# First graph-convolution layer: the Wg0 product on plain fp32 operands instead of a three-pass fp32r split, with startup semaphores renumbered and optional stage-list overrides

A Trainium2 kernel in raw Bass, reviewed for correctness before it was run.

## The reference

~~~python
import numpy as np
import jax
import jax.numpy as jnp
def _softmax(x, axis=-1):
    return jax.nn.softmax(x, axis=axis)
def _gelu(x):
    return jax.nn.gelu(x, approximate=True)
def _silu(x):
    return jax.nn.silu(x)
def _sigmoid(x):
    return jax.nn.sigmoid(x)
def _layernorm(x, axis=-1, eps=1e-05):
    m = jnp.mean(x, axis=axis, keepdims=True)
    v = jnp.var(x, axis=axis, keepdims=True)
    return (x - m) / jnp.sqrt(v + eps)
def _scatter_add(tgt, idx, src, axis=0):
    return tgt.at[idx].add(src)
def _segment_sum(src, seg, n):
    return jax.ops.segment_sum(src, seg, n)
kernel_name = 'mk_adj_resnorm_d2_adj_r2_0a1044'
def setup_inputs(seed: int=0):
    np.random.seed(seed)
    _w = jnp.asarray
    def _rec_inputs():
        import jax
        import jax.numpy as jnp
        _gk = jax.random.key(seed)
        x = -0.000125 + 0.9999 * jax.random.normal(jax.random.fold_in(_gk, 1), (128, 128, 128), jnp.float32)
        _w = (1.0 + jnp.arange(128, dtype=jnp.float32)) ** (-0.5)
        _w = _w / _w.mean()
        _pij = jnp.clip(0.03125 * _w[:, None] * _w[None, :], 0.0, 1.0)
        _a = jax.random.uniform(jax.random.fold_in(_gk, 2), (128, 128)) < _pij
        _a = jnp.logical_or(_a, jnp.swapaxes(_a, -1, -2))
        _a = jnp.logical_or(_a, jnp.eye(128, dtype=bool))
        _af = _a.astype(jnp.float32)
        _af = _af * jax.random.uniform(jax.random.fold_in(_gk, 3), (128, 128), jnp.float32, 0.05, 0.000488281)
        adj = _af
        return (x, adj)
    x, adj = _rec_inputs()
    def _L0_gnn_setup():
        import jax, jax.numpy as jnp
        import numpy as np
        B, T, D, H = (64, 1024, 128, 128)
        MAX_SKIP = 4
        def _lstm_last(Wih, Whh, bih, bhh, xs):
            N, _, Hd = xs.shape
            bias = bih + bhh
            def step(carry, x_t):
                h, c = carry
                g = x_t @ Wih.T + h @ Whh.T + bias
                i, f, gg, o = jnp.split(g, 4, axis=-1)
                c = jax.nn.sigmoid(f) * c + jax.nn.sigmoid(i) * jnp.tanh(gg)
                h = jax.nn.sigmoid(o) * jnp.tanh(c)
                return ((h, c), None)
            init = (jnp.zeros((N, Hd), xs.dtype), jnp.zeros((N, Hd), xs.dtype))
            (h_last, _), _ = jax.lax.scan(step, init, jnp.swapaxes(xs, 0, 1))
            return h_last
        key = jax.random.key(seed)
        ks = jax.random.split(key, 8)
        s = 0.05
        x = jax.random.normal(ks[0], (B, T, D), jnp.float32)
        adj = jax.random.uniform(ks[1], (T, T), jnp.float32) / T
        Wg0 = jax.random.normal(ks[2], (D, H), jnp.float32) * s
        bg0 = jnp.zeros((H,), jnp.float32)
        Wg1 = jax.random.normal(ks[3], (H, H), jnp.float32) * s
        bg1 = jnp.zeros((H,), jnp.float32)
        Wih = jax.random.normal(ks[4], (MAX_SKIP, 4 * H, H), jnp.float32) * s
        Whh = jax.random.normal(ks[5], (MAX_SKIP, 4 * H, H), jnp.float32) * s
        bih = jax.random.normal(ks[6], (MAX_SKIP, 4 * H), jnp.float32) * s
        bhh = jax.random.normal(ks[7], (MAX_SKIP, 4 * H), jnp.float32) * s
        return dict(x=x, adj=adj, Wg0=Wg0, bg0=bg0, Wg1=Wg1, bg1=bg1, Wih=Wih, Whh=Whh, bih=bih, bhh=bhh)
    _L0_gnn_all = _L0_gnn_setup()
    _L0_gnn_in = {k: v for k, v in _L0_gnn_all.items() if k in ('Wg0', 'bg0', 'Wg1', 'bg1', 'Wih', 'Whh', 'bih', 'bhh')}
    del _L0_gnn_all
    def _L1_gnn_setup():
        import jax, jax.numpy as jnp
        import numpy as np
        B, J, F_IN, F_OUT = (8192, 17, 128, 128)
        key = jax.random.key(seed)
        k1, k2, k3, k4 = jax.random.split(key, 4)
        gain = 1.414
        bound = gain * np.sqrt(6.0 / (F_IN + F_OUT))
        W = jax.random.uniform(k2, (3, F_IN, F_OUT), dtype=jnp.float32, minval=-bound, maxval=bound)
        stdv = 1.0 / np.sqrt(F_OUT)
        bias = jax.random.uniform(k4, (F_OUT,), dtype=jnp.float32, minval=-stdv, maxval=stdv)
        return {'x': jax.random.normal(k1, (B, J, F_IN), dtype=jnp.float32), 'W': W, 'adj': jax.random.uniform(k3, (J, J), dtype=jnp.float32), 'bias': bias}
    _L1_gnn_all = _L1_gnn_setup()
    _L1_gnn_in = {k: v for k, v in _L1_gnn_all.items() if k in ('W', 'bias')}
    del _L1_gnn_all
    return {'x': x, 'adj': adj, 'L0_gnn_Wg0': _L0_gnn_in['Wg0'], 'L0_gnn_bg0': _L0_gnn_in['bg0'], 'L0_gnn_Wg1': _L0_gnn_in['Wg1'], 'L0_gnn_bg1': _L0_gnn_in['bg1'], 'L0_gnn_Wih': _L0_gnn_in['Wih'], 'L0_gnn_Whh': _L0_gnn_in['Whh'], 'L0_gnn_bih': _L0_gnn_in['bih'], 'L0_gnn_bhh': _L0_gnn_in['bhh'], 'L1_gnn_W': _L1_gnn_in['W'], 'L1_gnn_bias': _L1_gnn_in['bias']}
def reference(x, adj, L0_gnn_Wg0, L0_gnn_bg0, L0_gnn_Wg1, L0_gnn_bg1, L0_gnn_Wih, L0_gnn_Whh, L0_gnn_bih, L0_gnn_bhh, L1_gnn_W, L1_gnn_bias):
    import jax
    import jax.numpy as jnp
    def _L0_gnn_ref(x, adj, Wg0, bg0, Wg1, bg1, Wih, Whh, bih, bhh):
        import jax, jax.numpy as jnp
        import numpy as np
        B, T, D, H = (64, 1024, 128, 128)
        MAX_SKIP = 4
        def _lstm_last(Wih, Whh, bih, bhh, xs):
            N, _, Hd = xs.shape
            bias = bih + bhh
            def step(carry, x_t):
                h, c = carry
                g = x_t @ Wih.T + h @ Whh.T + bias
                i, f, gg, o = jnp.split(g, 4, axis=-1)
                c = jax.nn.sigmoid(f) * c + jax.nn.sigmoid(i) * jnp.tanh(gg)
                h = jax.nn.sigmoid(o) * jnp.tanh(c)
                return ((h, c), None)
            init = (jnp.zeros((N, Hd), xs.dtype), jnp.zeros((N, Hd), xs.dtype))
            (h_last, _), _ = jax.lax.scan(step, init, jnp.swapaxes(xs, 0, 1))
            return h_last
        h = jax.nn.relu(jnp.einsum('ts,bsh->bth', adj, x @ Wg0 + bg0))
        h = jax.nn.relu(jnp.einsum('ts,bsh->bth', adj, h @ Wg1 + bg1))
        Bv, Tv, Hd = h.shape
        for p in range(1, MAX_SKIP + 1):
            nw = Tv // p
            wins = h[:, :nw * p, :].reshape(Bv * nw, p, Hd)
            last = _lstm_last(Wih[p - 1], Whh[p - 1], bih[p - 1], bhh[p - 1], wins)
            idx = jnp.arange(nw) * p + (p - 1)
            h = h.at[:, idx, :].set(last.reshape(Bv, nw, Hd))
        return h
    def _L1_gnn_ref(x, W, adj, bias):
        import jax, jax.numpy as jnp
        import numpy as np
        B, J, F_IN, F_OUT = (8192, 17, 128, 128)
        adj_0 = jnp.diag(jnp.diagonal(adj))
        adj_1 = jnp.triu(adj, k=1)
        adj_2 = jnp.tril(adj, k=-1)
        h = jnp.einsum('bjf,kfo->kbjo', x, W)
        out = jnp.einsum('ij,bjo->bio', adj_0, h[0]) + jnp.einsum('ij,bjo->bio', adj_1, h[1]) + jnp.einsum('ij,bjo->bio', adj_2, h[2])
        return out + bias[None, None, :]
    x = _layernorm(x + _L0_gnn_ref(x, adj, L0_gnn_Wg0, L0_gnn_bg0, L0_gnn_Wg1, L0_gnn_bg1, L0_gnn_Wih, L0_gnn_Whh, L0_gnn_bih, L0_gnn_bhh), axis=-1)
    x = _layernorm(x + _L1_gnn_ref(x, L1_gnn_W, adj, L1_gnn_bias), axis=-1)
    return x
_drawn_inputs = setup_inputs
def setup_inputs(seed=0):
    import zlib
    import numpy as np
    out = dict(_drawn_inputs(seed))
    spreads = {'L0_gnn_bg0': (0.0, 0.8), 'L0_gnn_bg1': (0.0, 0.8)}
    factors = {'L0_gnn_Wg0': 8.0,
     'L0_gnn_Wg1': 8.0,
     'L0_gnn_Wih': 8.0,
     'L0_gnn_Whh': 8.0,
     'L0_gnn_bih': 2.76,
     'L0_gnn_bhh': 2.811}
    for name, (base, spread) in spreads.items():
        noise = np.random.default_rng([zlib.crc32(name.encode()), seed]).standard_normal(out[name].shape)
        drawn = base * np.exp(spread * noise) if base else spread * noise
        out[name] = jnp.asarray(drawn.astype(out[name].dtype))
    for name, factor in factors.items():
        out[name] = (out[name] * factor).astype(out[name].dtype)
    return out
~~~

## The kernel before

This version passed the check below.

Parts that the change does not touch are left out, as marked.

~~~python
import concourse.bass as bass
from concourse import mybir
from contextlib import ExitStack
B, T, D = 128, 128, 128
LEVELS = 4
CB = 16
CHUNKS = B // CB
CT = CB * T
STREAMS = 2
SB = CB // STREAMS
BANK = 512
WSCALE = 64.0
EPS = 1e-5
GI, GF, GG, GO = range(4)
def lstm(p, s, stream, *between):
    stream, part = stream if p == 1 else (stream, 0)
    return [("L", p, s, stream, part), *between, ("H", p, s, stream, part)]
def gate_list(stage):
    return (GG, GI, GO) if stage[2] == 0 else (GG, GI, GF, GO)
GCN_STAGES = ("gZ", "gH1", "gY", "gH2", "egZ", "egH1", "egY", "egH2", "loadx")
LSTM_STAGES = ("L", "H", "loadr", "pad")
TURN = (
# ... lines 23 to 32 left out
    + lstm(3, 1, 1, ("bias", 0, 8)) + [("K", 12, 4), ("eK", 12, 4)]
    + lstm(3, 2, 0, ("bias", 8, 8)) + [("O", 0, 4), ("eO", 0, 4)]
    + lstm(3, 2, 1, ("stats2", 0, 4)) + [("O", 4, 4), ("eO", 4, 4), ("pad",)]
    + lstm(4, 0, 0, ("stats2", 4, 4)) + [("O", 8, 4), ("eO", 8, 4)]
    + lstm(4, 0, 1, ("stats2", 8, 4)) + [("O", 12, 4), ("eO", 12, 4)]
    + lstm(4, 1, 0, ("stats2", 12, 4)) + [("var2", 0, 16)] + lstm(4, 1, 1) + [("shift2", 0, 16), ("gH2",), ("egH2",)]
    + lstm(4, 2, 0, ("apply2", 0, 2)) + [("apply2", 2, 2)] + lstm(4, 2, 1, ("apply2", 4, 2)) + [("apply2", 6, 2)]
    + lstm(4, 3, 0, ("apply2", 8, 2)) + [("apply2", 10, 2)]
    + lstm(4, 3, 1, ("apply2", 12, 2)) + [("apply2", 14, 2), ("store", 0, 16)])
def body(gcn, post, load=True):
    return [s for s in TURN if s[0] in LSTM_STAGES or (gcn if s[0] in GCN_STAGES else post)
            if load or s[0] != "loadx"]
PROLOGUE = [("loadx",), ("gZ",), ("egZ",), ("loadx",), ("gH1",), ("egH1",), ("w1",), ("gY",), ("egY",), ("gH2",),
            ("egH2",), ("pad",)]
def epilogue():
    first = [[("eT", b, 8), ("stats1", b, 4), ("stats1", b + 4, 4), ("var1", b, 8)] for b in (0, 8)]
    second = [[("shift1", b, 8)] + [st for c in (b, b + 4) for st in
              (("apply1", c, 2), ("applyd1", c + 2, 2), ("split", c, 4), ("K", c, 4), ("eK", c, 4))] for b in (0, 8)]
    third = [[("bias", b, 8)] + [st for c in (b, b + 4) for st in (("O", c, 4), ("eO", c, 4), ("stats2", c, 4))]
             + [("var2", b, 8)] for b in (0, 8)]
    fourth = [[("shift2", b, 8)] + [st for c in (b, b + 4) for st in (("apply2", c, 2), ("applyd2", c + 2, 2))]
              + [("store", b, 8)] for b in (0, 8)]
    return ([("T", 0, 8), ("T", 8, 8)] + first[0] + first[1] + second[0] + second[1]
            + third[0] + third[1] + fourth[0] + fourth[1])
EPILOGUE = epilogue()
BANKS = {"gZ": 4, "gH1": 4, "gY": 4, "gH2": 4, "T": None, "K": 4, "O": None, "L": None}
def aligned(stage):
    return stage[0] != "L" and banks_of(stage) > 1
def banks_of(stage):
    kind = stage[0]
    return BANKS[kind] or (len(gate_list(stage)) if kind == "L" else stage[2] * T // BANK)
ADDS = {
    "loadx": {"xg_loaded0": 16, "xg_loaded1": 16},
    "loadr": {"xr_loaded": 16},
    "gZ": {"for_act": 2},
    "egZ": {"z_hi_ready": 2, "z_ready": 2},
    "gH1": {"for_dve": 2},
    "egH1": {"h1_ready": 2},
    "gY": {"for_dve": 2},
    "egY": {"y_ready": 2},
    "gH2": {"for_act": 2},
    "egH2": {"h2_hi_ready": 2, "h2_ready": 2},
    "T": {"for_dve": 1},
    "eT": {"u_ready": 1},
    "K": {"for_act": 1},
# ... lines 78 to 100 left out
READ_BY = {"gZ": "z_ready", "gH1": "h1_ready", "gY": "y_ready", "gH2": "h2_ready", "T": "u_ready",
           "K": "zk_ready", "O": "v_ready", "L": "acts"}
DONE = {"split": "parts_ready", "hi": "hi_ready", "lo": "parts_ready", "pbias": "r_pool",
# ... lines 104 to 111 left out
NAMES = sorted({n for a in ADDS.values() for n in a} | set(adds(("L", 1, 1, 0, 0))))
class Segment:
    def __init__(self, stages, turns, chunk, before):
        self.stages, self.turns, self.chunk = stages, turns, chunk
        self.start = before.end() if before else dict.fromkeys(NAMES, 0)
# ... lines 117 to 161 left out
        if turn:
            return [self.read(*self.users[bank][turn - 1])]
        waits = {}
        for seg in ([self.before] if self.before else []) + ([self] if self.turns > 1 else []):
            for name, short in seg.last_reads(bank).items():
                waits[name] = min(short, waits.get(name, short))
        return [(name, self.start[name] - short) for name, short in sorted(waits.items())]
def make_segments():
    segs = [Segment(PROLOGUE, 1, -1, None)]
    for stages, turns in ((body(True, False), 1), (body(True, True), CHUNKS - 3), (body(True, True, False), 1),
                          (body(False, True), 1), (EPILOGUE, 1)):
        chunk = sum(seg.turns for seg in segs) - 1
        segs.append(Segment(stages, turns, chunk, segs[-1]))
    return segs
def build(nc, x, adj_t, w_ih, w_hh, b_ih, b_hh, wg0, bg0, wg1, bg1, w_l1, b_l1, out):
    fp32, fp32r, fp16 = mybir.dt.float32, mybir.dt.float32r, mybir.dt.float16
    ALU, ACT = mybir.AluOpType, mybir.ActivationFunctionType
    segments = make_segments()
    ctx = ExitStack()
    with ctx:
        def sb(name, shape, dt=fp32):
            return ctx.enter_context(nc.sbuf_tensor(name, shape, dt))
        def sem(name):
            return ctx.enter_context(nc.semaphore(name))
        adj_sb = sb("adj_sb", [T, T])
        adj3 = sb("adj3", [T, 3, T])
        adj3_hi = sb("adj3_hi", [T, 3, T], fp32r)
        adj3_lo = sb("adj3_lo", [T, 3, T], fp32r)
        wg0_sb = sb("wg0_sb", [D, D])
        wg0_hi = sb("wg0_hi", [D, D], fp32r)
        wg0_lo = sb("wg0_lo", [D, D], fp32r)
        wg1_sb = sb("wg1_sb", [D, D])
        wl1_sb = sb("wl1_sb", [D, 3, D])
        wih_sb = sb("wih_sb", [D, LEVELS, 4, D])
        whh_sb = sb("whh_sb", [D, LEVELS - 1, 4, D])
        w1_hi = sb("w1_hi", [D, 4, D], fp32r)
        w1_lo = sb("w1_lo", [D, 4, D], fp32r)
        wih_hi = sb("wih_hi", [D, LEVELS - 1, 4, D], fp16)
        wih_lo = sb("wih_lo", [D, LEVELS - 1, 4, D], fp16)
        whh_hi = sb("whh_hi", [D, LEVELS - 1, 4, D], fp16)
# ... lines 202 to 206 left out
        bg1_rows = sb("bg1_rows", [T, D])
        bl1_rows = sb("bl1_rows", [T, D])
        bias1 = sb("bias1", [D, T])
        neg_bias1 = sb("neg_bias1", [D, T])
        bias2 = sb("bias2", [T, D])
        ident = sb("ident", [D, D], fp16)
        minus_half = sb("minus_half", [T, CB])
        xg = sb("xg", [T, CB, D])
        xr = sb("xr", [T, CB, D])
        z_hi = sb("z_hi", [D, CB, T], fp32r)
        h1 = sb("h1", [D, CB, T])
        y = sb("y", [T, CB, D])
        h2_hi = sb("h2_hi", [D, CB, T], fp32r)
        h2_lo = sb("h2_lo", [D, CB, T], fp32r)
        h_hi = sb("h_hi", [D, CB, T], fp16)
        h_lo = sb("h_lo", [D, CB, T], fp16)
        u = sb("u", [T, CB, D])
        xn = sb("xn", [T, CB, D])
        xn_hi = sb("xn_hi", [T, CB, D], fp32r)
        xn_lo = sb("xn_lo", [T, CB, D], fp32r)
        z_lo = xn_lo
        zk = sb("zk", [D, CB, 3, T])
        v = sb("v", [T, CB, D])
        stats = sb("stats", [T, CB, 6])
        mean = sb("mean", [T, CB])
        diff = sb("diff", [T, CB])
        var = sb("var", [T, CB])
        rstd = [sb(f"rstd{norm}", [T, CB]) for norm in (1, 2)]
        shift = [sb(f"shift{norm}", [T, CB]) for norm in (1, 2)]
        gate = [[sb(f"gate{n}_{g}", [D, BANK]) for g in range(4)] for n in range(2)]
# ... lines 237 to 241 left out
        ps = ctx.enter_context(nc.psum_tensor("ps", [128, 8, BANK], fp32))
        S = {name: sem(name) for name in NAMES}
# ... lines 244 to 254 left out
        bias_made = sem("bias_made")
        def value(seg, n, name, k=None):
            at = seg.start[name] if k is None else seg.through[k][name]
            return at if n is None else n * seg.per_turn[name] + at
# ... lines 259 to 266 left out
        def sums(seg, k, nb):
            bank = seg.banks[k][0]
            return ps[:, bank:bank + nb * T // BANK, :].rearrange("t q (b d) -> t (q b) d", d=D)
        def pair(seg, k, half=0):
            bank = seg.banks[k][2 * half]
            return ps[:, bank:bank + 2, :].rearrange("d q (b t) -> d (q b) t", t=T)
# ... lines 273 to 281 left out
        SPLIT_AT = {("L", 1, 0, 1, 0): 2, ("L", 2, 0, 0, 0): 3, ("L", 3, 0, 0, 0): 4}
# ... lines 283 to 304 left out
        def _(sp):
# ... lines 306 to 327 left out
            for half in range(2):
                sp.dma_start(xg[:, half * SB:(half + 1) * SB, :], x[:, half * SB:(half + 1) * SB, :]
                             ).then_inc(S[f"xg_loaded{half}"], 16)
                if half == 0:
                    for dst, src in ((wg0_sb[:, :], wg0), (wg1_sb[:, :], wg1), (bg1_rows[:, :], bg1)):
                        sp.dma_start(dst, src).then_inc(w_loaded, 16)
            for dst, src in ((wih_sb[:, 0, :, :], w_ih[:, 0, :, :]), (bih_sb[:, :, :], b_ih), (bhh_sb[:, :, :], b_hh)):
                sp.dma_start(dst, src).then_inc(level1_loaded, 16)
# ... lines 336 to 341 left out
            walk(sp, run, segments[1:])
            sp.wait_ge(S["stored"], segments[-1].end()["stored"])
        W_LOADS, LEVEL1_LOADS, LEVEL_LOADS, POST_LOADS = 3 * 16, 3 * 16, 2 * 16, 2 * 16
        @block.gpsimd
        def _(pool):
# ... lines 347 to 356 left out
            def run(seg, n, k, stage):
                if stage[0] in ("var1", "var2"):
                    pool.wait_ge(S["var_ready"], value(seg, n, "var_ready", k))
                    some = slice(stage[1], stage[1] + stage[2])
                    nc.gpsimd.tensor_tensor(out=rstd[int(stage[0][-1]) - 1][:, some], in0=var[:, some],
                                            in1=minus_half[:, some],
                                            op=ALU.pow).then_inc(S["rstd_ready"], 1)
                elif stage[0] == "pbias":
# ... lines 365 to 367 left out
                    nc.gpsimd.tensor_tensor(out=xn[:, b0:b0 + nb, :], in0=xn[:, b0:b0 + nb, :],
                                            in1=bl1_rows[:, :].unsqueeze(1).broadcast_to([T, nb, D]),
                                            op=ALU.add).then_inc(S["r_pool"], 1)
            pool.wait_ge(masks_made, 6)
            walk(pool, run, segments)
        @block.scalar
        def _(act):
            def run(seg, n, k, stage):
                kind = stage[0]
                if seg is segments[1] and stage in SPLIT_AT:
                    act.wait_ge(lstm_loaded[SPLIT_AT[stage] - 2], LEVEL_LOADS)
                    for w, hi, lo in weight_parts(SPLIT_AT[stage]):
                        nc.scalar.activation(hi, w, ACT.Copy, scale=WSCALE).then_inc(hi_made, 1)
                if kind in ("egZ", "egH2", "eK"):
                    products = value(seg, n, "for_act", seg.stages.index((kind[1:], *stage[1:])))
                    for half in range(2):
                        if kind != "eK":
                            act.wait_ge(S["for_act"], products - 1 + half)
                        elif half == 0:
                            act.wait_ge(S["for_act"], products)
                        if kind == "egZ":
                            nc.scalar.activation(z_hi[:, half * SB:(half + 1) * SB, :], pair(seg, seg.stages.index((kind[1:],)), half),
                                                 ACT.Copy).then_inc(S["z_hi_ready"], 1)
                        elif kind == "egH2":
                            nc.scalar.activation(h2_hi[:, half * SB:(half + 1) * SB, :], pair(seg, seg.stages.index((kind[1:],)), half),
                                                 ACT.Relu).then_inc(S["h2_hi_ready"], 1)
                        else:
                            b0, bank = stage[1] + 2 * half, seg.banks[seg.stages.index(("K", *stage[1:]))][2 * half]
                            nc.scalar.activation(zk[:, b0:b0 + 2, :, :].rearrange("d b k t -> d b (k t)"),
                                                 ps[:, bank:bank + 2, 0:3 * T], ACT.Copy).then_inc(S["zk_ready"], 1)
                elif kind == "L":
                    _, p, s, stream, part = stage
                    unit, w = lstm_index(seg, k) % 2, windows(stage)
                    gates = gate_list(stage)
                    if not (seg.start["h_done"] == 0 and lstm_index(seg, k) < 2):
                        act.wait_ge(S["h_done"], unit_done(seg, n, k, 2))
                    ready = value(seg, n, "gates", k)
                    for j, g in enumerate(gates):
                        act.wait_ge(S["gates"], ready - len(gates) + 1 + j)
                        nc.scalar.activation(gate[unit][g][:, 0:w], ps[:, seg.banks[k][j], 0:w],
                                             ACT.Tanh if g == GG else ACT.Sigmoid,
                                             bias=gate_bias[:, p - 1, g:g + 1],
                                             scale=1.0 if p == 1 else 1.0 / WSCALE).then_inc(S["acts"], 1)
                elif kind == "H":
                    unit, w = lstm_index(seg, k) % 2, windows(stage)
                    act.wait_ge(S["c_ready"], value(seg, n, "c_ready", k))
                    nc.scalar.activation(tanh_c[unit][:, 0:w], cell[unit][:, 0:w],
                                         ACT.Tanh).then_inc(S["tanhc"], 1)
                elif kind in ("apply1", "apply2"):
# ... lines 417 to 419 left out
                    for other, at in made(seg, n, k, b0, nb, f"shift{norm + 1}"):
                        act.wait_ge(S[other], at)
                    for b in range(b0, b0 + nb):
                        last = nc.scalar.activation(dst[:, b, :], src[:, b, :], ACT.Identity,
                                                    bias=shift[norm][:, b:b + 1],
                                                    scale=rstd[norm][:, b:b + 1])
                    last.then_inc(S[name], 1)
                elif kind == "hi":
                    b0, nb = stage[1:]
                    for other, at in made(seg, n, k, b0, nb, "apply1", "applyd1"):
                        act.wait_ge(S[other], at)
                    nc.scalar.activation(xn_hi[:, b0:b0 + nb, :], xn[:, b0:b0 + nb, :],
                                         ACT.Copy).then_inc(S["hi_ready"], 1)
            walk(act, run, segments[:1])
            act.wait_ge(split_done, 3)
            walk(act, run, segments[1:])
        @block.vector
        def _(dve):
            dve.wait_ge(bias_ps, 1)
            nc.vector.tensor_copy(bias1[:, :], ps[:, 6, 0:T]).then_inc(bias_made, 1)
            nc.vector.tensor_scalar(neg_bias1[:, :], ps[:, 6, 0:T], -1.0, None, ALU.mult).then_inc(bias_made, 1)
            def split(src, hi, lo, count):
                nc.vector.tensor_copy(hi, src).then_inc(split_done, 1)
                dve.wait_ge(split_done, count)
                nc.vector.tensor_tensor(out=lo, in0=src, in1=hi.bitcast(fp32), op=ALU.subtract).then_inc(split_done, 1)
            dve.wait_ge(w_loaded, W_LOADS)
            split(wg0_sb[:, :], wg0_hi[:, :], wg0_lo[:, :], 1)
            dve.wait_ge(bias_ps, 2)
            nc.vector.tensor_tensor(out=bias2[:, :], in0=ps[:, 7, 0:D], in1=bg1_rows[:, :],
                                    op=ALU.add).then_inc(bias_made, 1)
            def low_weights(p):
                dve.wait_ge(hi_made, 2 * (p - 1))
                for w, hi, lo in weight_parts(p):
                    nc.vector.scalar_tensor_tensor(out=lo, in0=w, scalar=WSCALE, in1=hi, op0=ALU.mult,
                                                   op1=ALU.subtract).then_inc(lo_made, 1)
            def variances(seg, n, k, b0, nb):
                base = value(seg, n, "dve_order", k) - 5
                count = [0]
                def link(ins, wait=True):
                    count[0] += 1
                    ins.then_inc(S["dve_order"], 1)
                    if wait:
                        dve.wait_ge(S["dve_order"], base + count[0])
                dve.wait_ge(S["stats_ready"], value(seg, n, "stats_ready", k))
                even, odd, in_even, in_odd = (stats[:, b0:b0 + nb, field] for field in (1, 4, 2, 5))
                d, m, q = (t[:, b0:b0 + nb] for t in (diff, mean, var))
# ... lines 466 to 470 left out
                nc.vector.scalar_tensor_tensor(out=q, in0=d, scalar=0.25, in1=q,
                                               op0=ALU.mult, op1=ALU.add).then_inc(S["var_ready"], 1)
            def run(seg, n, k, stage):
                kind = stage[0]
                if seg is segments[1] and stage in SPLIT_AT:
                    low_weights(SPLIT_AT[stage])
                if seg is segments[1] and stage == ("L", 4, 0, 0, 0):
                    dve.wait_ge(masks_made, 6)
                    flat = "s k t -> s (k t)"
                    split(adj3[:, :, :].rearrange(flat), adj3_hi[:, :, :].rearrange(flat),
                          adj3_lo[:, :, :].rearrange(flat), 6)
                    dve.wait_ge(post_loaded, POST_LOADS)
                if kind == "w1":
                    dve.wait_ge(level1_loaded, LEVEL1_LOADS)
                    nc.vector.tensor_tensor(out=gate_bias[:, :, :], in0=bih_sb[:, :, :], in1=bhh_sb[:, :, :],
                                            op=ALU.add).then_inc(split_done, 1)
                    split(wih_sb[:, 0, :, :].rearrange("k g n -> k (g n)"), w1_hi[:, :, :].rearrange("k g n -> k (g n)"),
                          w1_lo[:, :, :].rearrange("k g n -> k (g n)"), 4)
                if kind in ("egZ", "egH1", "egY", "egH2", "eT", "eO"):
                    made_by = seg.stages.index((kind[1:], *stage[1:]))
                    products = value(seg, n, "for_dve", made_by)
                if kind == "egY" and seg is segments[0]:
                    dve.wait_ge(bias_made, 3)
                if kind in ("egH1", "egY"):
                    dst, tile, op, name = ((h1, neg_bias1, ALU.max, "h1_ready") if kind == "egH1" else
                                           (y, bias2, ALU.add, "y_ready"))
                    for half in range(2):
                        dve.wait_ge(S["for_dve"], products - 1 + half)
                        nc.vector.tensor_tensor(out=dst[:, half * SB:(half + 1) * SB, :],
                                                in0=pair(seg, made_by, half),
                                                in1=tile[:, :].unsqueeze(1).broadcast_to([128, SB, 128]),
                                                op=op).then_inc(S[name], 1)
                elif kind == "egZ":
                    for half in range(2):
                        dve.wait_ge(S["z_hi_ready"], value(seg, n, "z_hi_ready", k) - 1 + half)
                        some = slice(half * SB, (half + 1) * SB)
                        nc.vector.tensor_tensor(out=z_lo[:, some, :], in0=pair(seg, made_by, half),
                                                in1=z_hi[:, some, :].bitcast(fp32),
                                                op=ALU.subtract).then_inc(S["z_ready"], 1)
                elif kind == "egH2":
                    for half in range(2):
                        dve.wait_ge(S["h2_hi_ready"], value(seg, n, "h2_hi_ready", k) - 1 + half)
                        some = slice(half * SB, (half + 1) * SB)
                        nc.vector.scalar_tensor_tensor(out=h2_lo[:, some, :], in0=pair(seg, made_by, half), scalar=0.0,
                                                       in1=h2_hi[:, some, :].bitcast(fp32), op0=ALU.max,
                                                       op1=ALU.subtract).then_inc(S["h2_ready"], 1)
                elif kind == "eT":
                    b0, nb = stage[1:]
                    dve.wait_ge(S["for_dve"], products)
                    dve.wait_ge(S["xr_loaded"], value(seg, n, "xr_loaded"))
                    nc.vector.tensor_tensor(out=u[:, b0:b0 + nb, :], in0=sums(seg, made_by, nb),
                                            in1=xr[:, b0:b0 + nb, :], op=ALU.add).then_inc(S["u_ready"], 1)
                elif kind == "eO":
                    b0, nb = stage[1:]
# ... lines 525 to 527 left out
                    if seg.start["out_ready"] or n is not None:
                        dve.wait_ge(S["stored"], value(seg, n, "stored"))
                    nc.vector.tensor_tensor(out=v[:, b0:b0 + nb, :], in0=sums(seg, made_by, nb),
                                            in1=xn[:, b0:b0 + nb, :], op=ALU.add).then_inc(S["v_ready"], 1)
                elif kind in ("stats1", "stats2"):
                    b0, nb = stage[1:]
                    for name, at in made(seg, n, k, b0, nb, "eT" if kind == "stats1" else "eO"):
                        dve.wait_ge(S[name], at)
                    for b in range(b0, b0 + nb):
                        last = nc.vector.bn_stats(stats[:, b, :], (u if kind == "stats1" else v)[:, b, :])
                    last.then_inc(S["stats_ready"], 1)
                elif kind in ("var1", "var2"):
                    variances(seg, n, k, *stage[1:])
                elif kind in ("shift1", "shift2"):
                    norm, some = int(kind[-1]) - 1, slice(stage[1], stage[1] + stage[2])
                    at = max(j for j in range(k) if seg.stages[j][0] == f"var{norm + 1}"
                             and seg.stages[j][1:] == stage[1:])
                    dve.wait_ge(S["rstd_ready"], value(seg, n, "rstd_ready", at))
                    nc.vector.scalar_tensor_tensor(out=shift[norm][:, some], in0=mean[:, some], scalar=-0.5,
                                                   in1=rstd[norm][:, some],
                                                   op0=ALU.mult, op1=ALU.mult).then_inc(S["shift_ready"], 1)
                elif kind in ("applyd1", "applyd2"):
# ... lines 550 to 554 left out
                    for b in range(b0, b0 + nb):
                        last = nc.vector.tensor_scalar(dst[:, b, :], src[:, b, :], rstd[norm][:, b:b + 1],
                                                       shift[norm][:, b:b + 1], ALU.mult, ALU.add)
                    last.then_inc(S[DONE[kind]], 1)
                elif kind == "split":
                    b0, nb = stage[1:]
                    for name, at in made(seg, n, k, b0, nb, "apply1", "applyd1"):
                        dve.wait_ge(S[name], at)
                    some = slice(b0, b0 + nb)
                    nc.vector.tensor_copy(xn_hi[:, some, :], xn[:, some, :]).then_inc(S["dve_order"], 1)
                    dve.wait_ge(S["dve_order"], value(seg, n, "dve_order", k))
                    nc.vector.tensor_tensor(out=xn_lo[:, some, :], in0=xn[:, some, :],
                                            in1=xn_hi[:, some, :].bitcast(fp32),
# ... lines 568 to 576 left out
                elif kind == "bias":
# ... lines 578 to 580 left out
                    nc.vector.tensor_tensor(out=xn[:, b0:b0 + nb, :], in0=xn[:, b0:b0 + nb, :],
                                            in1=bl1_rows[:, :].unsqueeze(1).broadcast_to([T, nb, D]),
                                            op=ALU.add).then_inc(S["r_ready"], 1)
                elif kind in ("L", "H"):
                    _, p, s, stream, part = stage
# ... lines 586 to 597 left out
                    else:
# ... lines 599 to 602 left out
                        dve.wait_ge(S["dve_order"], order)
                        nc.vector.tensor_tensor(out=c, in0=c, in1=g_[GG], op=ALU.add).then_inc(S["c_ready"], 1)
                    if kind == "L":
                        return
# ... lines 607 to 611 left out
                    dve.wait_ge(S["acts"], acts)
                    dve.wait_ge(S["tanhc"], value(seg, n, "tanhc", k))
                    nc.vector.tensor_tensor(out=h, in0=g_[GO], in1=tc, op=ALU.mult).then_inc(S["dve_order"], 1)
                    dve.wait_ge(S["dve_order"], order - 1)
                    h = shaped(h_new[unit], stage)
                    nc.vector.tensor_copy(hi, h).then_inc(S["dve_order"], 1)
                    dve.wait_ge(S["dve_order"], order)
                    nc.vector.tensor_tensor(out=lo, in0=h, in1=hi, op=ALU.subtract).then_inc(S["h_done"], 1)
            walk(dve, run, segments)
        @block.tensor
        def _(pe):
            pe.wait_ge(adj_loaded, 16)
            pe.wait_ge(bg0_loaded, 16)
            nc.tensor.matmul(ps[:, 6, 0:T], bg0_rows[:, :], adj_sb[:, :], start=True, stop=True).then_inc(bias_ps, 1)
            def free(seg, n, k, j, count=1):
                waits = {}
# ... lines 628 to 630 left out
                for name, at in waits.items():
                    pe.wait_ge(S[name], at if n is None else n * seg.per_turn[name] + at)
            def run(seg, n, k, stage):
                kind = stage[0]
                if kind not in BANKS:
                    return
                if seg is segments[1] and kind == "L" and stage[1] > 1 and stage[2:4] == (0, 0):
                    pe.wait_ge(lo_made, 2 * (stage[1] - 1))
                if seg is segments[2] and k == 0:
                    pe.wait_ge(post_loaded, POST_LOADS)
                    pe.wait_ge(split_done, 7)
                    pe.wait_ge(masks_made, 3)
                if kind == "gZ":
                    for half in range(2):
                        if seg is segments[0] and half == 1:
                            pe.wait_ge(w_loaded, W_LOADS)
                            pe.wait_ge(bias_made, 2)
                            nc.tensor.matmul(ps[:, 7, 0:D], bias1[:, :], wg1_sb[:, :], start=True,
                                             stop=True).then_inc(bias_ps, 1)
                        name = f"xg_loaded{half}"
                        pe.wait_ge(S[name], value(seg, n, name, k))
                        free(seg, n, k, 2 * half, 2)
                        for j in range(SB):
                            last = nc.tensor.matmul(pair(seg, k, half)[:, j, :], xg[:, half * SB + j, :],
                                                    adj_sb[:, :], start=True, stop=True)
                        last.then_inc(S["for_act"], 1)
                elif kind == "gH1":
                    if seg is segments[0]:
                        pe.wait_ge(bias_made, 3)
                        pe.wait_ge(split_done, 2)
                    for half in range(2):
                        free(seg, n, k, 2 * half, 2)
                        pe.wait_ge(S["z_ready"], value(seg, n, "z_ready", seg.stages.index(("egZ",))) - 1 + half)
                        for q in (2 * half, 2 * half + 1):
                            o, some = ps[:, seg.banks[k][q], :], slice(4 * q, 4 * q + 4)
                            nc.tensor.matmul(o, wg0_hi[:, :], z_hi[:, some, :], start=True, stop=False)
                            nc.tensor.matmul(o, wg0_hi[:, :], z_lo[:, some, :], start=False, stop=False)
                            last = nc.tensor.matmul(o, wg0_lo[:, :], z_hi[:, some, :], start=False, stop=True)
                        last.then_inc(S["for_dve"], 1)
                elif kind == "gY":
                    for half in range(2):
                        free(seg, n, k, 2 * half, 2)
                        pe.wait_ge(S["h1_ready"], value(seg, n, "h1_ready", seg.stages.index(("egH1",))) - 1 + half)
                        for j in range(SB):
                            last = nc.tensor.matmul(pair(seg, k, half)[:, j, :], h1[:, half * SB + j, :],
                                                    wg1_sb[:, :], start=True, stop=True)
                        last.then_inc(S["for_dve"], 1)
                elif kind == "gH2":
                    for half in range(2):
                        free(seg, n, k, 2 * half, 2)
                        pe.wait_ge(S["y_ready"], value(seg, n, "y_ready", seg.stages.index(("egY",))) - 1 + half)
                        for j in range(SB):
                            last = nc.tensor.matmul(pair(seg, k, half)[:, j, :], y[:, half * SB + j, :],
                                                    adj_sb[:, :], start=True, stop=True)
                        last.then_inc(S["for_act"], 1)
                elif kind == "T":
                    b0, nb = stage[1:]
                    free(seg, n, k, 0, len(seg.banks[k]))
                    pe.wait_ge(S["h_done"], value(seg, n, "h_done") - (1 if b0 + nb <= SB else 0))
                    for j in range(nb):
                        o = sums(seg, k, nb)[:, j, :]
                        nc.tensor.matmul(o, h_hi[:, b0 + j, :], ident[:, :], start=True, stop=False)
                        last = nc.tensor.matmul(o, h_lo[:, b0 + j, :], ident[:, :], start=False, stop=True)
                    last.then_inc(S["for_dve"], 1)
                elif kind == "K":
                    b0, nb = stage[1:]
                    for name, at in made(seg, n, k, b0, nb, "split", "lo"):
                        pe.wait_ge(S[name], at)
                    a_hi, a_lo = (t[:, :, :].rearrange("s k t -> s (k t)") for t in (adj3_hi, adj3_lo))
                    for j in range(nb):
# ... lines 701 to 704 left out
                        last = nc.tensor.matmul(o, xn_lo[:, b0 + j, :], a_hi, start=False, stop=True)
                    last.then_inc(S["for_act"], 1)
                elif kind == "O":
                    b0, nb = stage[1:]
                    free(seg, n, k, 0, len(seg.banks[k]))
                    for name, at in made(seg, n, k, b0, nb, "eK"):
                        pe.wait_ge(S[name], at)
                    for j in range(nb):
                        for part in range(3):
                            last = nc.tensor.matmul(sums(seg, k, nb)[:, j, :], zk[:, b0 + j, part, :],
                                                    wl1_sb[:, part, :], start=part == 0, stop=part == 2)
                    last.then_inc(S["for_dve"], 1)
                elif kind == "L":
                    _, p, s, stream, part = stage
                    gates = gate_list(stage)
                    if p == 1:
                        pe.wait_ge(S["h2_ready"], value(seg, n, "h2_ready") - 1 + stream)
                        for j, g in enumerate(gates):
                            free(seg, n, k, j)
# ... lines 724 to 727 left out
                            nc.tensor.matmul(o, w1_lo[:, g, :], x_hi, start=False,
                                             stop=True).then_inc(S["gates"], 1)
                        return
                    if s == 0:
                        pe.wait_ge(S["h_done"], unit_done(seg, n, k, 3 if p == 2 and stream == 0 else 2))
                    x_hi, x_lo = positions(h_hi, stage), positions(h_lo, stage)
                    w_hi, w_lo = wih_hi[:, p - 2, :, :], wih_lo[:, p - 2, :, :]
                    for j, g in enumerate(gates):
# ... lines 736 to 740 left out
                        if s == 0:
                            last.then_inc(S["gates"], 1)
                    if s > 0:
                        pe.wait_ge(S["h_done"], unit_done(seg, n, k, 2))
                        x_hi, x_lo = shaped(prev_hi[stream], stage), shaped(prev_lo[stream], stage)
                        w_hi, w_lo = whh_hi[:, p - 2, :, :], whh_lo[:, p - 2, :, :]
                        for j, g in enumerate(gates):
                            o = shaped(ps[:, seg.banks[k][j], :], stage)
                            nc.tensor.matmul(o, w_hi[:, g, :], x_hi, start=False, stop=False)
                            nc.tensor.matmul(o, w_hi[:, g, :], x_lo, start=False, stop=False)
                            nc.tensor.matmul(o, w_lo[:, g, :], x_hi, start=False,
                                             stop=True).then_inc(S["gates"], 1)
            walk(pe, run, segments[:1])
            pe.wait_ge(split_done, 5)
            walk(pe, run, segments[1:])
def kernel(**inputs):
    import numpy as np
    import concourse.bacc as bacc
    from concourse.bass_utils import run_bass_kernel_spmd
    def f(a):
        return np.asarray(a)
    ih, hh = f(inputs["L0_gnn_Wih"]), f(inputs["L0_gnn_Whh"])
    rows = lambda a: np.broadcast_to(f(a)[None, :], (T, D))
# ... lines 764 to 779 left out
    for name, a in arrays.items():
        feeds[name] = np.ascontiguousarray(a)
        aps.append(nc.dram_tensor(name, a.shape, mybir.dt.float32, kind="ExternalInput").ap())
    out = nc.dram_tensor("out", (T, B, D), mybir.dt.float32, kind="ExternalOutput").ap()
# ... lines 784 to 787 left out
~~~

## The change

The first GCN layer's Wg0 product becomes one fp32 matmul per PSUM bank, reading `wg0_sb` and a single fp32 tile `z`, in place of three fp32r matmuls over high and low parts. The Scalar engine alone now evacuates `gZ` and signals `z_ready`, so the Vector engine loses its `egZ` subtraction, and `xn_lo` is no longer shared with `z_lo`. The startup split of Wg0 goes away, and every `split_done` threshold drops by two. `FIRST`, `LAST` and a `turn` argument let other stage lists be substituted later; for now they change nothing.

~~~diff
--- before.py
+++ after.py
@@ -38,10 +38,10 @@
     + lstm(4, 1, 0, ("stats2", 12, 4)) + [("var2", 0, 16)] + lstm(4, 1, 1) + [("shift2", 0, 16), ("gH2",), ("egH2",)]
     + lstm(4, 2, 0, ("apply2", 0, 2)) + [("apply2", 2, 2)] + lstm(4, 2, 1, ("apply2", 4, 2)) + [("apply2", 6, 2)]
     + lstm(4, 3, 0, ("apply2", 8, 2)) + [("apply2", 10, 2)]
     + lstm(4, 3, 1, ("apply2", 12, 2)) + [("apply2", 14, 2), ("store", 0, 16)])
-def body(gcn, post, load=True):
-    return [s for s in TURN if s[0] in LSTM_STAGES or (gcn if s[0] in GCN_STAGES else post)
+def body(gcn, post, load=True, turn=None):
+    return [s for s in turn or TURN if s[0] in LSTM_STAGES or (gcn if s[0] in GCN_STAGES else post)
             if load or s[0] != "loadx"]
 PROLOGUE = [("loadx",), ("gZ",), ("egZ",), ("loadx",), ("gH1",), ("egH1",), ("w1",), ("gY",), ("egY",), ("gH2",),
             ("egH2",), ("pad",)]
 def epilogue():
@@ -54,8 +54,9 @@
               + [("store", b, 8)] for b in (0, 8)]
     return ([("T", 0, 8), ("T", 8, 8)] + first[0] + first[1] + second[0] + second[1]
             + third[0] + third[1] + fourth[0] + fourth[1])
 EPILOGUE = epilogue()
+FIRST = LAST = None
 BANKS = {"gZ": 4, "gH1": 4, "gY": 4, "gH2": 4, "T": None, "K": 4, "O": None, "L": None}
 def aligned(stage):
     return stage[0] != "L" and banks_of(stage) > 1
 def banks_of(stage):
@@ -64,9 +65,9 @@
 ADDS = {
     "loadx": {"xg_loaded0": 16, "xg_loaded1": 16},
     "loadr": {"xr_loaded": 16},
     "gZ": {"for_act": 2},
-    "egZ": {"z_hi_ready": 2, "z_ready": 2},
+    "egZ": {"z_ready": 2},
     "gH1": {"for_dve": 2},
     "egH1": {"h1_ready": 2},
     "gY": {"for_dve": 2},
     "egY": {"y_ready": 2},
@@ -167,10 +168,10 @@
                 waits[name] = min(short, waits.get(name, short))
         return [(name, self.start[name] - short) for name, short in sorted(waits.items())]
 def make_segments():
     segs = [Segment(PROLOGUE, 1, -1, None)]
-    for stages, turns in ((body(True, False), 1), (body(True, True), CHUNKS - 3), (body(True, True, False), 1),
-                          (body(False, True), 1), (EPILOGUE, 1)):
+    for stages, turns in ((FIRST or body(True, False), 1), (body(True, True), CHUNKS - 3), (body(True, True, False), 1),
+                          (LAST or body(False, True), 1), (EPILOGUE, 1)):
         chunk = sum(seg.turns for seg in segs) - 1
         segs.append(Segment(stages, turns, chunk, segs[-1]))
     return segs
 def build(nc, x, adj_t, w_ih, w_hh, b_ih, b_hh, wg0, bg0, wg1, bg1, w_l1, b_l1, out):
@@ -187,10 +188,8 @@
         adj3 = sb("adj3", [T, 3, T])
         adj3_hi = sb("adj3_hi", [T, 3, T], fp32r)
         adj3_lo = sb("adj3_lo", [T, 3, T], fp32r)
         wg0_sb = sb("wg0_sb", [D, D])
-        wg0_hi = sb("wg0_hi", [D, D], fp32r)
-        wg0_lo = sb("wg0_lo", [D, D], fp32r)
         wg1_sb = sb("wg1_sb", [D, D])
         wl1_sb = sb("wl1_sb", [D, 3, D])
         wih_sb = sb("wih_sb", [D, LEVELS, 4, D])
         whh_sb = sb("whh_sb", [D, LEVELS - 1, 4, D])
@@ -212,9 +211,9 @@
         ident = sb("ident", [D, D], fp16)
         minus_half = sb("minus_half", [T, CB])
         xg = sb("xg", [T, CB, D])
         xr = sb("xr", [T, CB, D])
-        z_hi = sb("z_hi", [D, CB, T], fp32r)
+        z = sb("z", [D, CB, T])
         h1 = sb("h1", [D, CB, T])
         y = sb("y", [T, CB, D])
         h2_hi = sb("h2_hi", [D, CB, T], fp32r)
         h2_lo = sb("h2_lo", [D, CB, T], fp32r)
@@ -223,9 +222,8 @@
         u = sb("u", [T, CB, D])
         xn = sb("xn", [T, CB, D])
         xn_hi = sb("xn_hi", [T, CB, D], fp32r)
         xn_lo = sb("xn_lo", [T, CB, D], fp32r)
-        z_lo = xn_lo
         zk = sb("zk", [D, CB, 3, T])
         v = sb("v", [T, CB, D])
         stats = sb("stats", [T, CB, 6])
         mean = sb("mean", [T, CB])
@@ -385,10 +383,10 @@
                             act.wait_ge(S["for_act"], products - 1 + half)
                         elif half == 0:
                             act.wait_ge(S["for_act"], products)
                         if kind == "egZ":
-                            nc.scalar.activation(z_hi[:, half * SB:(half + 1) * SB, :], pair(seg, seg.stages.index((kind[1:],)), half),
-                                                 ACT.Copy).then_inc(S["z_hi_ready"], 1)
+                            nc.scalar.activation(z[:, half * SB:(half + 1) * SB, :], pair(seg, seg.stages.index((kind[1:],)), half),
+                                                 ACT.Copy).then_inc(S["z_ready"], 1)
                         elif kind == "egH2":
                             nc.scalar.activation(h2_hi[:, half * SB:(half + 1) * SB, :], pair(seg, seg.stages.index((kind[1:],)), half),
                                                  ACT.Relu).then_inc(S["h2_hi_ready"], 1)
                         else:
@@ -430,24 +428,23 @@
                         act.wait_ge(S[other], at)
                     nc.scalar.activation(xn_hi[:, b0:b0 + nb, :], xn[:, b0:b0 + nb, :],
                                          ACT.Copy).then_inc(S["hi_ready"], 1)
             walk(act, run, segments[:1])
-            act.wait_ge(split_done, 3)
+            act.wait_ge(split_done, 1)
             walk(act, run, segments[1:])
         @block.vector
         def _(dve):
             dve.wait_ge(bias_ps, 1)
             nc.vector.tensor_copy(bias1[:, :], ps[:, 6, 0:T]).then_inc(bias_made, 1)
             nc.vector.tensor_scalar(neg_bias1[:, :], ps[:, 6, 0:T], -1.0, None, ALU.mult).then_inc(bias_made, 1)
+            dve.wait_ge(bias_ps, 2)
+            dve.wait_ge(w_loaded, W_LOADS)
+            nc.vector.tensor_tensor(out=bias2[:, :], in0=ps[:, 7, 0:D], in1=bg1_rows[:, :],
+                                    op=ALU.add).then_inc(bias_made, 1)
             def split(src, hi, lo, count):
                 nc.vector.tensor_copy(hi, src).then_inc(split_done, 1)
                 dve.wait_ge(split_done, count)
                 nc.vector.tensor_tensor(out=lo, in0=src, in1=hi.bitcast(fp32), op=ALU.subtract).then_inc(split_done, 1)
-            dve.wait_ge(w_loaded, W_LOADS)
-            split(wg0_sb[:, :], wg0_hi[:, :], wg0_lo[:, :], 1)
-            dve.wait_ge(bias_ps, 2)
-            nc.vector.tensor_tensor(out=bias2[:, :], in0=ps[:, 7, 0:D], in1=bg1_rows[:, :],
-                                    op=ALU.add).then_inc(bias_made, 1)
             def low_weights(p):
                 dve.wait_ge(hi_made, 2 * (p - 1))
                 for w, hi, lo in weight_parts(p):
                     nc.vector.scalar_tensor_tensor(out=lo, in0=w, scalar=WSCALE, in1=hi, op0=ALU.mult,
@@ -477,21 +474,21 @@
                 if seg is segments[1] and stage == ("L", 4, 0, 0, 0):
                     dve.wait_ge(masks_made, 6)
                     flat = "s k t -> s (k t)"
                     split(adj3[:, :, :].rearrange(flat), adj3_hi[:, :, :].rearrange(flat),
-                          adj3_lo[:, :, :].rearrange(flat), 6)
+                          adj3_lo[:, :, :].rearrange(flat), 4)
                     dve.wait_ge(post_loaded, POST_LOADS)
                 if kind == "w1":
                     dve.wait_ge(level1_loaded, LEVEL1_LOADS)
                     nc.vector.tensor_tensor(out=gate_bias[:, :, :], in0=bih_sb[:, :, :], in1=bhh_sb[:, :, :],
                                             op=ALU.add).then_inc(split_done, 1)
                     split(wih_sb[:, 0, :, :].rearrange("k g n -> k (g n)"), w1_hi[:, :, :].rearrange("k g n -> k (g n)"),
-                          w1_lo[:, :, :].rearrange("k g n -> k (g n)"), 4)
-                if kind in ("egZ", "egH1", "egY", "egH2", "eT", "eO"):
+                          w1_lo[:, :, :].rearrange("k g n -> k (g n)"), 2)
+                if kind == "egY" and seg is segments[0]:
+                    dve.wait_ge(bias_made, 3)
+                if kind in ("egH1", "egY", "egH2", "eT", "eO"):
                     made_by = seg.stages.index((kind[1:], *stage[1:]))
                     products = value(seg, n, "for_dve", made_by)
-                if kind == "egY" and seg is segments[0]:
-                    dve.wait_ge(bias_made, 3)
                 if kind in ("egH1", "egY"):
                     dst, tile, op, name = ((h1, neg_bias1, ALU.max, "h1_ready") if kind == "egH1" else
                                            (y, bias2, ALU.add, "y_ready"))
                     for half in range(2):
@@ -499,15 +496,8 @@
                         nc.vector.tensor_tensor(out=dst[:, half * SB:(half + 1) * SB, :],
                                                 in0=pair(seg, made_by, half),
                                                 in1=tile[:, :].unsqueeze(1).broadcast_to([128, SB, 128]),
                                                 op=op).then_inc(S[name], 1)
-                elif kind == "egZ":
-                    for half in range(2):
-                        dve.wait_ge(S["z_hi_ready"], value(seg, n, "z_hi_ready", k) - 1 + half)
-                        some = slice(half * SB, (half + 1) * SB)
-                        nc.vector.tensor_tensor(out=z_lo[:, some, :], in0=pair(seg, made_by, half),
-                                                in1=z_hi[:, some, :].bitcast(fp32),
-                                                op=ALU.subtract).then_inc(S["z_ready"], 1)
                 elif kind == "egH2":
                     for half in range(2):
                         dve.wait_ge(S["h2_hi_ready"], value(seg, n, "h2_hi_ready", k) - 1 + half)
                         some = slice(half * SB, (half + 1) * SB)
@@ -637,9 +627,9 @@
                 if seg is segments[1] and kind == "L" and stage[1] > 1 and stage[2:4] == (0, 0):
                     pe.wait_ge(lo_made, 2 * (stage[1] - 1))
                 if seg is segments[2] and k == 0:
                     pe.wait_ge(post_loaded, POST_LOADS)
-                    pe.wait_ge(split_done, 7)
+                    pe.wait_ge(split_done, 5)
                     pe.wait_ge(masks_made, 3)
                 if kind == "gZ":
                     for half in range(2):
                         if seg is segments[0] and half == 1:
@@ -656,17 +646,14 @@
                         last.then_inc(S["for_act"], 1)
                 elif kind == "gH1":
                     if seg is segments[0]:
                         pe.wait_ge(bias_made, 3)
-                        pe.wait_ge(split_done, 2)
                     for half in range(2):
                         free(seg, n, k, 2 * half, 2)
                         pe.wait_ge(S["z_ready"], value(seg, n, "z_ready", seg.stages.index(("egZ",))) - 1 + half)
                         for q in (2 * half, 2 * half + 1):
-                            o, some = ps[:, seg.banks[k][q], :], slice(4 * q, 4 * q + 4)
-                            nc.tensor.matmul(o, wg0_hi[:, :], z_hi[:, some, :], start=True, stop=False)
-                            nc.tensor.matmul(o, wg0_hi[:, :], z_lo[:, some, :], start=False, stop=False)
-                            last = nc.tensor.matmul(o, wg0_lo[:, :], z_hi[:, some, :], start=False, stop=True)
+                            last = nc.tensor.matmul(ps[:, seg.banks[k][q], :], wg0_sb[:, :], z[:, 4 * q:4 * q + 4, :],
+                                                    start=True, stop=True)
                         last.then_inc(S["for_dve"], 1)
                 elif kind == "gY":
                     for half in range(2):
                         free(seg, n, k, 2 * half, 2)
@@ -750,9 +737,9 @@
                             nc.tensor.matmul(o, w_hi[:, g, :], x_lo, start=False, stop=False)
                             nc.tensor.matmul(o, w_lo[:, g, :], x_hi, start=False,
                                              stop=True).then_inc(S["gates"], 1)
             walk(pe, run, segments[:1])
-            pe.wait_ge(split_done, 5)
+            pe.wait_ge(split_done, 3)
             walk(pe, run, segments[1:])
 def kernel(**inputs):
     import numpy as np
     import concourse.bacc as bacc
~~~

## The check

The check is the build for the chip, then a run in the instruction-level simulator with its race detector on. The run must end, and the outputs must be finite and agree with the reference within bounds. The ways it can end:

A. it passes
B. a data race: two accesses to the same memory (SBUF, PSUM or DRAM) that nothing orders, a PSUM bank conflict among them
C. a semaphore race: a wait that different increments can meet, or an increment or clear that is not ordered with a wait and can change what the wait sees
D. deadlock or hang: instructions wait on each other for ever, whether the build finds the cycle, the simulator stops, or the run times out
E. NaN or inf turns up in an output or on the way
F. wrong values: finite, but they differ from the reference by more than the check allows
G. a read of memory that was never written or still holds another tile's data, or an access out of bounds
H. the build refuses the kernel: no space, an operand or instruction that the hardware rules do not allow, or a check of the builder such as low-precision accumulation
I. the chip stops the program with an error

## The review, before the run

The greatest risk is the renumbered `split_done`, because one stale threshold could hang an engine.

- **Increments.** Only the Vector engine increments it. `gate_bias` brings it to 1, the w1 copy to 2, the w1 subtraction to 3, the adj3 copy to 4 and the adj3 subtraction to 5.
- **Vector waits.** The counts passed to `split` are 2 and 4, and each equals the copy just issued.
- **ACT.** It waits for 1 before `segments[1:]`, which covers `gate_bias`.
- **PE.** It waits for 3 before `segments[1:]` (w1_hi and w1_lo) and for 5 at `segments[2]` (adj3_hi and adj3_lo). The old values 3, 5 and 7 all drop by exactly two. The removed `pe.wait_ge(split_done, 2)` guarded only the wg0 parts, which no longer exist.

**`z_ready`.**
- `ADDS` still gives `egZ` two increments. ACT now makes both, one per half, and the Vector branch that made them is deleted, so there is one producer.
- `gH1` waits for the after-`egZ` value `- 1 + half`. Half 0 uses q = 0 and 1, which is rows 0 to 7 of `z`. Half 1 uses rows 8 to 15. This matches `SB = 8`.
- `READ_BY["gZ"]` is still `z_ready`, and ACT is now the only reader of those banks, so `free` still releases them after the last read.

**Reuse of `z`.** ACT overwrites half of it after waiting on `for_act` for this turn's `gZ`. PE issues that `gZ` after the previous turn's `gH1`, and matmuls complete in program order (the Trainium skill, "TensorE: Matmul & The Clock Gate"). The same edge protected `z_hi` before.

**Lost transitive edges.** The old path was ACT to Vector to PE.
- h1: the Vector engine rewrites it after `for_dve` from the new `gH1`, which PE issues after the old `gY`.
- y: the same argument holds through `gY`.
- xn_lo: the next turn's writes follow `eO`, whose `for_dve` comes from an `O` issued after `K`.
- h2 keeps its own `h2_hi_ready` and `h2_ready`.
- PSUM reuse takes explicit per-bank waits.
- The segment built with `body(False, True)` already ran the LSTM and post stages with no `egZ`.

**Startup.**
- The Vector engine now waits `bias_ps` 2, then `w_loaded` 48, before `bias2`. PE supplies the second `bias_ps` after `bias_made` 2, which the Vector engine has already issued, so there is no cycle.
- `gH1` still waits `bias_made` 3, so banks 6 and 7 have been read and `neg_bias1` is complete before `egH1`.
- `wg0_sb` is covered by PE's own `pe.wait_ge(w_loaded, W_LOADS)` in the prologue `gZ`. All three loads must finish to reach 48.
- The `bias_made` wait in `egY` only moves above the computation of `products`.

**Shapes and legality.** Each matmul has a 128×128 fp32 stationary operand, a 4×128 = 512-column fp32 moving operand and one full bank as output. The skill's TensorE page allows 512 moving columns for every dtype, and 512 fp32 fill one PSUM bank. The three-dimensional moving view into a flat 512-column output was already used with `z_hi`. Each matmul is its own group with `start=True, stop=True`, so nothing accumulates on stale data. SBUF use falls by two [128, 128] tiles.

**Numerics.** A plain fp32 product replaces a three-term approximation of it, and `gZ`, `gY` and `O` already use fp32 matmuls. `z` is an exact copy of the PSUM values. Both halves are written before they are read.

**Stage lists.** `FIRST or body(True, False)` and `turn or TURN` fall back to the old lists, so banks and per-turn counts keep their layout. Only the `z_hi_ready` name disappears.

The place that deserves least trust is the set of unshown lines, chiefly the sync engine's load waits. A leftover `S["z_hi_ready"]` would fail with a KeyError, and an old `split_done` threshold could hang. Every visible use has been updated consistently.

A 92%, B 2%, C 1%, D 2%, E 0.3%, F 0.7%, G 0.5%, H 1.3%, I 0.2%

Forecast: A

## The result

The version passed the check.

## Why

The pass shows that this version built, ended, raised no race and stayed within bounds. The slips below were not run; they are read from the code.

**`split_done`.** In the printed lines only the Vector engine increments it, and the total there is now 5. `gate_bias` makes 1, the w1 copy 2, the w1 subtraction 3, the adj3 copy 4 and the adj3 subtraction 5. The new thresholds fit that list:
- 2 and 4 in the two `split` calls;
- `act.wait_ge(split_done, 1)` for `gate_bias`;
- `pe.wait_ge(split_done, 3)` for the w1 parts;
- `pe.wait_ge(split_done, 5)` for the adj3 parts.

A single old number would have stopped the kernel in most places. A `split` count left at 4 makes the Vector engine wait for increments it issues only later, and one left at 6 is above the total of 5. A 7 left at `segments[2]` is never reached. PE's old 5 before `segments[1:]` needs the adj3 split, which stands at stage `("L", 4, 0, 0, 0)` of `segments[1]`, after LSTM work that needs PE.

An ACT threshold left at 3 would still be met by the w1 subtraction, so it would only wait longer.

**The removed `pe.wait_ge(split_done, 2)`.** In `PROLOGUE` the order is `gH1`, `egH1`, `w1`. With the wg0 split gone, the first increment of `split_done` is in `w1`. On the Vector engine `w1` follows `egH1`, which waits on `for_dve` from `gH1`. Had the wait stayed, PE in `gH1` would have waited for `w1`, while the Vector engine in `egH1` waited for PE. Its data role has passed to `pe.wait_ge(w_loaded, W_LOADS)` in the prologue `gZ`, which precedes `gH1` on PE and covers `wg0_sb`.

**`z_ready`.** `ADDS` gives two per `egZ`, and ACT makes exactly two, in half order, each attached to the activation that writes that half of `z`. `gH1` waits for the final value less one for half 0 and for the final value for half 1. Half 0 reads rows 0 to 7 (q = 0, 1) and half 1 reads rows 8 to 15. A second producer of `z_ready` would have made the counter run ahead of the table.

**PSUM of `gZ`.** `READ_BY` still names `z_ready`. ACT is the only reader left, so the release of a bank follows its last read.

**Reuse of `z`.** ACT waits on `for_act` from the new `gZ`, which PE issues after the earlier `gH1`. The next write of `z` therefore comes after the last matmul that read it.

**Startup.** Both increments of `bias_made` that PE needs before it makes the second `bias_ps` are issued before `dve.wait_ge(bias_ps, 2)`. The reverse order would have been a cycle. `bias2` also keeps its own `w_loaded` wait, which covers `bg1_rows`. PE's wait for `bias_made` 3 in `gH1` puts the three bias operations before `egH1` reads `neg_bias1`, by way of `for_dve`.

**Shapes.** Each product fills one 512-column bank and is its own group, with `start=True, stop=True`.

The evidence does not settle the margin of error, nor whether the change saves time. Bank placement and several waits are among the left-out lines, so those orderings rest on the pass rather than on quoted code.

## On a chip

No run on a chip is shown, so speed and the silicon's rounding of the new fp32 Wg0 product stay open. The Trainium skill's PSUM page says that two engines in one bank and quadrant at once raise an error and spoil data; the visible code guards the `gZ` banks with `z_ready` and `free`, and that the remaining lines do so on silicon rests only on the simulator's pass.

## The review in hindsight

The forecast was right. The deciding step was the full recount of `split_done`: five increments listed in order, then every visible wait set beside them. Its Startup paragraph also showed that `wg0_sb`, which `gH1` now reads, is covered by PE's `w_loaded` wait.

There is one real weakness, in the paragraph on lost transitive edges. Removing the Vector `egZ` removed a wait of the Vector engine on ACT in every turn that runs the GCN. The review followed h1, y, xn_lo, h2 and PSUM, but not other tiles that ACT reads and the Vector engine rewrites, such as `shift` and the sources of `apply1` and `apply2`.

It leaned instead on "The segment built with `body(False, True)` already ran the LSTM and post stages with no `egZ`". That segment is a single turn with no GCN stages, so it says little about reuse of the GCN tiles between repeated turns.

Visible lines close part of the gap. `split` waits on `apply1` through `made`, `eO` waits on `stored` before it rewrites `v`, and in the `H` stages the Vector engine still waits for ACT's `tanhc`, which ACT issues after its earlier stages.

The review also treated the deleted `split_done` wait as merely unneeded. It did not say that keeping it would have deadlocked the prologue.

## What to carry to other kernels

When a producer step is deleted from a counted semaphore, list every remaining increment in order and recompute every wait, including waits of the producing engine on itself. A wait whose remaining increments come only after work that depends on that wait deadlocks as it stands; if it is removed, any data it guarded that is still read needs another guard. When a stage leaves one engine, also check which of that engine's later writes relied on its wait: for each tile, find the remaining edge from the last reader to the next writer.
